# A change to a kernel

A Trainium2 kernel in raw Bass. Each change is traced through the code before it is run; then its result is given, and at the end why.

## The inputs

From the reference program:

~~~python
kernel_name = 'mk_hybrid_d2_jaxref_r8_2f9783'
~~~

The reference program's inputs, by name, type and shape:

~~~text
L0_attn_a_x: float32 [4, 512, 128]
L0_attn_a_w_qkv: float32 [128, 384]
L0_attn_a_w_proj: float32 [128, 128]
L0_attn_a_q_gamma: float32 [8]
L0_attn_a_q_beta: float32 [8]
L0_attn_a_k_gamma: float32 [8]
L0_attn_a_k_beta: float32 [8]
L0_attn_b_W_dq: float32 [128, 32]
L0_attn_b_W_uq: float32 [32, 128]
L0_attn_b_W_dkv: float32 [128, 32]
L0_attn_b_W_uk: float32 [32, 128]
L0_attn_b_W_uv: float32 [32, 128]
L0_attn_b_W_o: float32 [128, 128]
L0_ffn_Wqkv: float32 [6, 128, 3072]
L0_ffn_q_scale: float32 [6, 64]
L0_ffn_k_scale: float32 [6, 64]
L0_ffn_Wo: float32 [6, 1024, 128]
L0_ffn_ln_g: float32 [6, 128]
L0_ffn_ln_b: float32 [6, 128]
L0_ffn_W1: float32 [6, 128, 682]
L0_ffn_b1: float32 [6, 682]
L0_ffn_W2: float32 [6, 341, 128]
L0_ffn_b2: float32 [6, 128]
L1_attn_a_w_qkv: float32 [128, 384]
L1_attn_a_proj_matrix: float32 [16, 8, 32]
L1_attn_a_w_out: float32 [128, 128]
L1_attn_a_b_out: float32 [128]
L1_attn_b_w_qkv: float32 [3, 16, 8, 128]
L1_attn_b_w_o: float32 [128, 128]
L1_ffn_w_gate: int32 [384, 128]
L1_ffn_w_up: int32 [384, 128]
L1_ffn_w_down: int32 [128, 384]
~~~

## The kernel

This version passes the check below. Parts that the changes do not touch are left out, as marked.

~~~python
import numpy as np
from contextlib import ExitStack
import concourse.bass as bass
from concourse import mybir
from concourse.alu_op_type import AluOpType as ALU
F32 = mybir.dt.float32
BF16 = mybir.dt.bfloat16
I32 = mybir.dt.int32
ACT = mybir.ActivationFunctionType
AX = mybir.AxisListType
P = 128
BATCH, SEQ = 4, 512
TOK = BATCH * SEQ
EPS = 1e-5
DEPTH, HEADS, HD, WIN = 6, 16, 64, 32
INNER = HEADS * HD
QKV = 3 * INNER
FF = int(P * 4 * 2 / 3)
FF_ROWS = [min(P, FF - P * j) for j in range(3)]
UNITS = 4
TB = SEQ // P
SLOTS = UNITS * TB
KEYS = WIN + P
# ... lines 24 to 26 left out
FF_LOADS = 12
NORM_SCALE = 2.0 ** 16
AHEAD = 80
class Events:
    def __init__(self, ctx, nc, name):
        self.sem = ctx.enter_context(nc.semaphore(name))
# ... lines 33 to 35 left out
    def past(self, n):
        self.start += n
class Counts:
    def __init__(self, eng, turn, per_turn):
        self.eng, self.turn, self.per_turn, self.bases = eng, turn, per_turn, {}
    def wait(self, e, n):
        k = self.per_turn[e]
        if k not in self.bases:
            base = self.turn * k
            self.bases[k] = base if isinstance(base, int) else self.eng.snap(base)
        self.eng.wait_ge(e.sem, self.bases[k] + (e.start + n))
# ... lines 47 to 103 left out
def load_and_transpose(core):
    nc, d = core.nc, core.d
    loaded, loaded_id, made, turned, moved = core.events("ld_x", "ld_ident", "consts_made", "x_turned", "x_moved")
    with ExitStack() as ctx:
# ... lines 108 to 114 left out
        def _(pool):
            pool.memset(core.mean_w[:, :], 1.0 / P).then_inc(made.sem, 1)
            pool.memset(core.small[:, EPS_COL:EPS_COL + 1], EPS).then_inc(made.sem, 1)
            pool.memset(core.small[:, LN_UP_COL:LN_UP_COL + 1], float(8.0 * np.log(2.0))).then_inc(made.sem, 1)
# ... lines 119 to 157 left out
def normalise(core, add_z):
# ... lines 159 to 162 left out
    with ExitStack() as ctx:
# ... lines 164 to 177 left out
        def _(dve):
# ... lines 179 to 186 left out
            for b in range(BATCH):
                dve.wait_ge(rstd.sem, rstd.at(b + 1))
                dve.tensor_tensor(z[:, cols[b]], c[:, cols[b]], r[:, cols[b]], ALU.mult).then_inc(done.sem, 1)
        @block.scalar
        def _(act):
            act.preload_act_table_set("natural_log_exp_and_others")
            for b in range(BATCH):
                act.wait_ge(centred.sem, centred.at(b + 1))
                act.activation(q[:, cols[b]], c[:, cols[b]], ACT.Square).then_inc(squared.sem, 1)
# ... lines 196 to 201 left out
    if add_z:
        added.past(BATCH)
    for e in (mean, centred, squared, var, ln, rstd, done):
        e.past(BATCH)
# ... lines 206 to 211 left out
def local_block(core):
    nc, d, x, z, ps = core.nc, core.d, core.x, core.z, core.ps
    ev = core.events
    qk_ready, v_ready, tr_ready, s_ready, pt_ready, pbt_ready, av_ready, wo_ready, ff_mm = ev(
        "qk_ready", "v_ready", "tr_ready", "s_ready", "pt_ready", "pbt_ready", "av_ready", "wo_ready", "ff_mm")
    sq_done, v_kept, q_kept, exp_done, ln_done, inv_done, o_kept, ff_act = ev(
        "sq_done", "v_kept", "q_kept", "exp_done", "ln_done", "inv_done", "o_kept", "ff_act")
    rope_done, ss_done, ssc_done, k_kept, max_done, recip_done, pt_kept, pbt_kept, z_added, ff_dve, tables_done, xs_done, fs_done, shift_done = ev(
        "rope_done", "ss_done", "ssc_done", "k_kept", "max_done", "recip_done", "pt_kept", "pbt_kept", "z_added", "ff_dve", "tables_done", "xs_done", "fs_done", "shift_done")
    sum_done, qkr_done, pn_done, cleared = ev("sum_done", "qkr_done", "pn_done", "cleared")
    ld_wq, ld_scales, ld_wo, ld_ff, ld_tables = ev("ld_wq", "ld_scales", "ld_wo", "ld_ff", "ld_tables")
    per_slot = [qk_ready, tr_ready, s_ready, pt_ready, av_ready, sq_done, q_kept, ln_done, inv_done,
                rope_done, ss_done, ssc_done, k_kept, max_done, recip_done, pt_kept, sum_done, qkr_done, pn_done]
    per_turn = {exp_done: 2 * SLOTS, v_ready: 3 * UNITS, v_kept: 3 * UNITS, pbt_ready: UNITS, wo_ready: UNITS, o_kept: UNITS,
                pbt_kept: UNITS, z_added: UNITS, ff_mm: 9, ff_act: 7, ff_dve: 6, xs_done: 1, fs_done: 1}
    for e in per_slot:
        per_turn[e] = SLOTS
    owner = {}
    for e in (qk_ready, v_ready, tr_ready, s_ready, pt_ready, pbt_ready, av_ready, wo_ready, ff_mm):
        owner[e] = "pe"
    for e in (sq_done, v_kept, q_kept, exp_done, ln_done, inv_done, o_kept, ff_act):
        owner[e] = "act"
    for e in (rope_done, ss_done, ssc_done, k_kept, max_done, recip_done, pt_kept, pbt_kept, z_added, ff_dve, xs_done, fs_done):
        owner[e] = "dve"
    for e in (sum_done, qkr_done, pn_done):
        owner[e] = "pool"
# ... lines 238 to 254 stand in the diff
    def start_ahead(eng, who):
        for e, w in owner.items():
            if w == who:
                eng.sem_inc(e.sem, AHEAD - (behind[e] if e in behind else 0))
# ... lines 259 to 265 stand in the diff
        wo = sb("wo", [P, INNER // P, P])
        w1 = sb("w1", [P, 2 * FF])
        w2 = sb("w2", [P, 3, P])
        ffc = sb("ffc", [P, 16])
        scales = sb("scales", [P, 2, 2, 2, HD // 2])
        base = sb("base", [P, 2, TB, 2 * HD])
        rope = sb("rope", [P, 2, TB, 2 * HD])
        bandf = sb("bandf", [P, 4 * KEYS])
        band = sb("band", [P, 4 * KEYS], BF16)
        xs = sb("xs", [P, WIN + SEQ])
        xtail = sb("xtail", [P, TB, WIN])
        sq = sb("sq", [P, 2, 512])
        ra = sb("ra", [P, 2, 512])
        rb = sb("rb", [P, 2, 512])
        qkr = sb("qkr", [P, 2, 512])
        ssq = sb("ssq", [P, 2, 8])
        inv = sb("inv", [P, 2, 8])
        qt = sb("qt", [P, 2, 256])
        kz = sb("kz", [P, 4, WIN + SEQ])
        pr = sb("pr", [P, 2, 4, KEYS])
        neg = sb("neg", [P, 2, 4])
        den = sb("den", [P, 2, 4])
        rden = sb("rden", [P, 2, 4])
        pn = sb("pn", [P, 2, 4, P])
        pb = sb("pb", [P, 2, 4, TB, WIN])
# ... lines 291 to 293 left out
        vs = sb("vs", [P, UNITS, TB, 256])
        vc = sb("vc", [P, UNITS, 256])
        ot = sb("ot", [P, 2, 512])
        fs = sb("fs", [P, SEQ])
        fc = sb("fc", [P, SEQ])
        fq = sb("fq", [P, SEQ])
        fr = sb("fr", [P, SEQ])
        fx = sb("fx", [P, SEQ])
        fh = sb("fh", [P, SEQ])
# ... lines 303 to 305 left out
        @block.sync
        def _(sp):
            sp.dma_start(base[:, 0, :, :], d["rope_straight"].rearrange("p (t c) -> p t c", t=TB)).then_inc(ld_tables.sem, 16)
            sp.dma_start(base[:, 1, :, :], d["rope_crossed"].rearrange("p (t c) -> p t c", t=TB)).then_inc(ld_tables.sem, 16)
            sp.dma_start(bandf[:, :], d["band"]).then_inc(ld_tables.sem, 16)
            sp.dma_start(quad[:, :], d["quadrant"]).then_inc(ld_tables.sem, 16)
            with sp.Fori(0, DEPTH) as l:
                turn = Turn(sp, l, 0)
                sp.wait_ge(ld_wq.sem, l * 16 + 16 + ld_wq.start)
                turn.wait(v_ready, -3 * UNITS * BATCH)
                turn.wait(qk_ready, -SLOTS * BATCH)
                sp.dma_start(wq[:, bass.ds(l % 2, 1), :], d["L0_ffn_Wqkv"][bass.ds(l, 1), :, :].rearrange("l p c -> p l c")).then_inc(ld_wq.sem, 16)
                sp.wait_ge(tables_done.sem, l * 2 + (tables_done.start + 3))
                for s, name in enumerate(("L0_ffn_q_scale", "L0_ffn_k_scale")):
                    row = d[name][bass.ds(l, 1), :]
                    for e in range(2):
                        half = row[:, e * 32:e * 32 + 32].to_broadcast([P, 32])
                        sp.dma_start(scales[:, 0, s, e, :], half).then_inc(ld_scales.sem, 16)
# ... lines 324 to 330 stand in the diff
                sp.dma_start(w2[0:FF_ROWS[2], 2, :], w2d[:, 2 * P:FF, :].rearrange("l p c -> p (l c)")).then_inc(ld_ff.sem, 16)
                for col, name in enumerate(("L0_ffn_ln_g", "L0_ffn_ln_b", "L0_ffn_b2")):
                    sp.dma_start(ffc[:, col:col + 1], d[name][bass.ds(l, 1), :].rearrange("l p -> p l")).then_inc(ld_ff.sem, 16)
                for half in range(2):
                    for j in range(3):
                        rows = FF_ROWS[j]
                        at = half * FF + j * P
                        sp.dma_start(ffc[0:rows, 3 + 3 * half + j:4 + 3 * half + j],
                                     d["L0_ffn_b1"][bass.ds(l, 1), at:at + rows].rearrange("l p -> p l")).then_inc(ld_ff.sem, 16)
        @block.gpsimd
        def _(pool):
            start_ahead(pool, "pool")
            pool.sem_inc(ld_wq.sem, 16)
            pool.sem_inc(ld_ff.sem, 16)
            pool.memset(w1[:, :], 0.0).then_inc(cleared.sem, 1)
            pool.memset(w2[:, :, :], 0.0).then_inc(cleared.sem, 1)
            pool.memset(ffc[:, :], 0.0).then_inc(cleared.sem, 1)
            pool.memset(kz[:, :, :], 0.0).then_inc(cleared.sem, 1)
# ... lines 349 to 351 left out
            pool.wait_ge(cleared.sem, cleared.at(CLEARED))
            def slot(turn, s, whole):
                sr = item(s, 1, whole)
                if sr is not None:
                    turn.wait(sum_done, sr + 1)
                    turn.wait(inv_done, sr + 1)
                    turn.wait(tr_ready, sr - 1)
                    pool.tensor_tensor(qkr[:, sr % 2, :].rearrange("p (h c) -> p h c", h=8),
                                       ra[:, sr % 2, :].rearrange("p (h c) -> p h c", h=8),
                                       inv[:, sr % 2, :, None].to_broadcast([P, 8, HD]), ALU.mult).then_inc(qkr_done.sem, 1)
                sc = item(s, LAG_PT, whole)
                if sc is not None:
                    g, t = divmod(sc, TB)
                    turn.wait(recip_done, sc + 1)
                    turn.wait(exp_done, 2 * sc + 2)
                    turn.wait(pt_ready, sc - 1)
                    pool.tensor_tensor(pn[:, sc % 2, :, :], pr[:, sc % 2, :, 0:P],
                                       rden[:, sc % 2, :, None].to_broadcast([P, 4, P]), ALU.mult)
                    if t == 0:
                        turn.wait(pbt_ready, g - 1)
                    pool.tensor_tensor(pb[:, g % 2, :, t, :], pr[:, sc % 2, :, P:KEYS],
                                       rden[:, sc % 2, :, None].to_broadcast([P, 4, WIN]), ALU.mult).then_inc(pn_done.sem, 1)
                if whole and s < SLOTS:
                    turn.wait(rope_done, s + 1)
                    pool.tensor_tensor(ra[:, s % 2, :], ra[:, s % 2, :], rb[:, s % 2, :], ALU.add).then_inc(sum_done.sem, 1)
            with pool.Fori(0, DEPTH) as l:
                with pool.Fori(0, BATCH) as b:
                    turn = Turn(pool, l, b)
                    for s in range(TURN_SLOTS):
                        slot(turn, s, True)
            turn = Turn(pool, DEPTH, 0)
            for s in range(TURN_SLOTS):
                slot(turn, s, False)
        @block.tensor
        def _(pe):
# ... lines 387 to 396 stand in the diff
                    turn.wait(k_kept, ss + 1)
                    for half in range(2):
                        bank = ps[:, SS[half], :]
                        turn.wait(exp_done, 2 * ss - 1 + half)
                        pe.matmul(bank[:, 0:2 * KEYS], core.ident16[:, :], band[:, 0 if st == 0 else 2 * KEYS:][:, 0:2 * KEYS], start=True, stop=False, skip_group_check=True)
                        for hh in range(2):
                            last = pe.matmul(bank[:, hh * KEYS:hh * KEYS + KEYS], qt[:, ss % 2, half * P:half * P + P],
                                             kz[:, 2 * half + hh, st * P:st * P + KEYS], start=False, stop=hh == 1, skip_group_check=True)
                    last.then_inc(s_ready.sem, 1)
                if fresh and s == 0:
                    turn.wait(xs_done, 1)
                    pe.wait_ge(ld_wq.sem, l * 16 + (ld_wq.start + 32))
                    turn.wait(ff_dve, -3)
                if fresh:
                    turn.wait(sq_done, s)
# ... lines 412 to 424 stand in the diff
                    turn.wait(q_kept, s - 1 if whole else 0)
                    turn.wait(k_kept, s - 1 if whole else 0)
                    for h in range(4):
                        last = pe.matmul(TR0[:, h * WIN:h * WIN + WIN], pb[96:P, gg % 2, h, :, :].rearrange("p t c -> p (t c)"), core.ident[96:P, 96:P], start=True, stop=True)
                    last.then_inc(pbt_ready.sem, 1)
# ... lines 430 to 436 stand in the diff
                        for k in range(2):
                            tt = 2 * t + k
                            last = pe.matmul(PJ1[:, k * 256:k * 256 + 256], xs[:, tt * P:tt * P + P], wv, start=True, stop=True)
                    else:
                        last = pe.matmul(PJ1[:, 0:256], xtail[:, :, :].rearrange("p t c -> p (t c)"), wv, start=True, stop=True)
                    last.then_inc(v_ready.sem, 1)
                if s in WO_GROUP and (whole or WO_GROUP[s] < 0):
                    gg = WO_GROUP[s]
                    turn.wait(o_kept, gg + 1)
                    if gg == 0:
                        pe.wait_ge(ld_wo.sem, l * 16 + (ld_wo.start + 16))
                    if whole:
                        turn.wait(v_kept, 3 * g + 3)
                    turn.wait(z_added, gg)
# ... lines 451 to 457 stand in the diff
                    turn.wait(k_kept, sr)
                    if sv is not None and sv % TB == 3:
                        turn.wait(pbt_kept, sv // TB + 1)
                    if sr == 0:
                        turn.wait(ff_dve, 0)
# ... lines 463 to 469 stand in the diff
                    for h in range(4):
                        last = pe.transpose(TR1[:, h * P:h * P + P], pn[:, sc % 2, h, :], core.ident[:, :])
                    last.then_inc(pt_ready.sem, 1)
                if sv is not None:
                    gg, tt = divmod(sv, TB)
                    turn.wait(pt_kept, sv + 1)
                    turn.wait(v_kept, 3 * gg + (3 if tt == 3 else tt // 2 + 1))
                    if tt == 0:
                        turn.wait(o_kept, gg)
                    for h in range(4):
                        half = 64 * (h % 2)
                        last = pe.matmul(ps[half:half + 64, PO[h // 2], tt * P:tt * P + P], vs[:, gg % UNITS, tt, h * HD:h * HD + HD],
                                         pt[:, sv % 2, h * P:h * P + P], start=tt == 0, stop=False, skip_group_check=True)
                    if tt == 3:
                        turn.wait(pbt_kept, gg + 1)
                        for h in range(4):
                            half = 64 * (h % 2)
# ... lines 487 to 507 stand in the diff
                        turn.wait(ff_act, 5 + j)
                        pe.matmul((PJ0, PJ1, TR0)[j][0:rows, :], w1[:, j * P:j * P + rows], fh[:, :], start=True, stop=True).then_inc(ff_mm.sem, 1)
                    turn.wait(ff_dve, 4)
                    for j in range(3):
                        if j == 2:
                            turn.wait(ff_dve, 5)
                        last = pe.matmul(PJ1, w2[0:FF_ROWS[j], j, :], fm[0:FF_ROWS[j], j, :], start=j == 0, stop=j == 2)
                    last.then_inc(ff_mm.sem, 1)
            with pe.Fori(0, DEPTH) as l:
                with pe.Fori(0, BATCH) as b:
# ... lines 518 to 544 stand in the diff
                    act.activation(inv[:, sr % 2, :], ssq[:, sr % 2, :], ACT.Ln, scale=NORM_SCALE).then_inc(ln_done.sem, 1)
                    turn.wait(ln_done, sr + 1)
                    act.activation(inv[:, sr % 2, :], inv[:, sr % 2, :], ACT.Exp, scale=-0.5, bias=core.small[:, LN_UP_COL:LN_UP_COL + 1]).then_inc(inv_done.sem, 1)
                    gv, tv = divmod(sr, TB)
                    if tv < 3:
                        turn.wait(v_ready, 3 * gv + tv + 1)
                        if tv < 2:
# ... lines 552 to 558 stand in the diff
                    act.activation(pt[:, sc % 2, :], TR1, ACT.Copy).then_inc(pt_kept.sem, 1)
                if s in O_GROUP and (whole or O_GROUP[s] < 0):
                    gg = O_GROUP[s]
                    turn.wait(av_ready, 4 * gg + 4)
                    turn.wait(wo_ready, gg)
                    act.activation(ot[:, :, :], ps[:, PO[0]:PO[1] + 1, :], ACT.Copy).then_inc(o_kept.sem, 1)
                if whole and s < SLOTS:
# ... lines 566 to 572 stand in the diff
                    turn.wait(recip_done, ss - 1)
                    for h in range(4):
                        last = act.activation(pr[:, ss % 2, h, :], ps[:, SS[h // 2], (h % 2) * KEYS:(h % 2) * KEYS + KEYS], ACT.Exp,
# ... lines 576 to 586 stand in the diff
                    for j in range(3):
                        turn.wait(ff_mm, 3 + j)
                        rows = FF_ROWS[j]
                        act.activation(gl[0:rows, j, :], (PJ0, PJ1, TR0)[j][0:rows, :], ACT.Gelu, bias=ffc[0:rows, 6 + j:7 + j]).then_inc(ff_act.sem, 1)
                    act.preload_act_table_set("natural_log_exp_and_others")
            with act.Fori(0, DEPTH) as l:
# ... lines 593 to 602 stand in the diff
            dve.tensor_scalar(to[64:P, at + 1:at + SEQ], z[64:P, bass.ds(col, SEQ - 1)], 1.0, None, ALU.mult).then_inc(sem, 1)
        def tails(dve):
            dve.tensor_copy(xtail[:, :, :], xs[:, WIN:].rearrange("p (t c) -> p t c", t=TB)[:, :, P - WIN:]).then_inc(xs_done.sem, 1)
        @block.vector
# ... lines 607 to 613 stand in the diff
            dve.wait_ge(shift_done.sem, shift_done.at(1))
            tails(dve)
# ... lines 616 to 624 stand in the diff
                    turn.wait(s_ready, sr - 2)
                    for e in range(2):
# ... lines 627 to 642 stand in the diff
                    turn.wait(av_ready, 4 * gg)
                    dve.tensor_tensor(pbt[:, :, :, :], TR0[:, 0:4 * WIN].rearrange("p (h c) -> p h c", h=4)[:, :, None, :].to_broadcast([P, 4, TB, WIN]),
                                      quad[:, None, :, None].to_broadcast([P, 4, TB, WIN]), ALU.mult).then_inc(pbt_kept.sem, 1)
                if whole and s < SLOTS:
                    turn.wait(sq_done, s + 1)
                    turn.wait(qkr_done, s - 1)
                    both = PJ0.rearrange("p (s h c) -> p s h c", s=2, h=4)
                    table = rope[:, 0, t, :].rearrange("p (s c) -> p s c", s=2)[:, :, None, :].to_broadcast([P, 2, 4, HD])
                    dve.tensor_tensor(ra[:, s % 2, :].rearrange("p (s h c) -> p s h c", s=2, h=4), both, table, ALU.mult)
                    halves = PJ0.rearrange("p (s h e c) -> p s h e c", s=2, h=4, e=2)[:, :, :, ::-1, :]
                    tableh = rope[:, 1, t, :].rearrange("p (s e c) -> p s e c", s=2, e=2)[:, :, None, :, :].to_broadcast([P, 2, 4, 2, HD // 2])
                    dve.tensor_tensor(rb[:, s % 2, :].rearrange("p (s h e c) -> p s h e c", s=2, h=4, e=2), halves, tableh, ALU.mult).then_inc(rope_done.sem, 1)
                if s in WO_GROUP and (whole or WO_GROUP[s] < 0):
                    gg = WO_GROUP[s]
                    turn.wait(z_added, gg)
                    turn.wait(wo_ready, gg + 1)
                    row = bass.ds(before if gg < 0 else b * SEQ, SEQ)
                    dve.tensor_tensor(z[:, row], z[:, row], PJ1, ALU.add).then_inc(z_added.sem, 1)
                if whole and s < SLOTS:
                    turn.wait(inv_done, s - 1)
                    dve.tensor_reduce(ssq[:, s % 2, :], sq[:, s % 2, :].rearrange("p (h c) -> p h c", h=8), AX.X, ALU.add).then_inc(ss_done.sem, 1)
                    turn.wait(ss_done, s + 1)
                    dve.tensor_scalar(ssq[:, s % 2, :], ssq[:, s % 2, :], 1e-24, None, ALU.max).then_inc(ssc_done.sem, 1)
                if ss is not None:
# ... lines 667 to 679 stand in the diff
                        shifted(dve, xs, WIN, (b + 1) % BATCH, shift_done.sem)
                        dve.wait_ge(shift_done.sem, turn.turn + (shift_done.start + 2))
                        tails(dve)
                if s == TURN_SLOTS - 1:
                    for j in range(3):
                        rows = FF_ROWS[j]
                        turn.wait(ff_mm, 6 + j)
# ... lines 687 to 693 stand in the diff
                for k in range(2):
                    dve.tensor_tensor(rope[:, k, :, :], base[:, k, :, :],
                                      scales[:, k, :, :, :].rearrange("p s e c -> p (s e c)")[:, None, :].to_broadcast([P, TB, 2 * HD]), ALU.mult).then_inc(tables_done.sem, 1)
# ... lines 697 to 712 stand in the diff
    ld_wq.past(16 + 16 * DEPTH)
    ld_scales.past(128 * DEPTH)
    ld_wo.past(16 * DEPTH)
    ld_ff.past(16 + 16 * FF_LOADS * DEPTH)
    ld_tables.past(64)
def swiglu(core, first):
    nc, d, x, z, ps = core.nc, core.d, core.x, core.z, core.ps
    ld_w, floated, scaled, turned, kept = core.events("sw_ld", "sw_floated", "sw_scaled", "sw_turned", "sw_kept")
    gate_mm, up_mm, y_mm, silu_done, h_done, added = core.events("sw_gate", "sw_up", "sw_y", "sw_silu", "sw_h", "sw_added")
    T = 3
    per_turn = {gate_mm: T, up_mm: T, silu_done: T, h_done: T, y_mm: 1, added: 1}
    if first:
        core.sw = core.sb(core.ctx, "sw", [P, 3, T, P])
    w = core.sw
    if first:
        with ExitStack() as ctx:
            wi = core.sb(ctx, "wi", [P, 3, T, P], I32)
            wf = core.sb(ctx, "wf", [P, 3, T, P])
# ... lines 731 to 737 left out
            def _(dve):
# ... lines 739 to 741 left out
                dve.tensor_scalar(wf[:, :, :, :], wf[:, :, :, :], float(np.float32(1.0 / 127.0)), None, ALU.mult).then_inc(scaled.sem, 1)
# ... lines 743 to 752 left out
    for e in per_turn:
        e.past(AHEAD)
    with ExitStack() as ctx:
# ... lines 756 to 759 left out
        def _(pe):
            for e in (gate_mm, up_mm, y_mm):
                pe.sem_inc(e.sem, AHEAD)
            with pe.Fori(0, BATCH) as b:
                turn = Counts(pe, b, per_turn)
                zb = z[:, bass.ds(b * SEQ, SEQ)]
# ... lines 766 to 776 left out
        def _(act):
            act.sem_inc(silu_done.sem, AHEAD)
            act.preload_act_table(ACT.Silu)
            with act.Fori(0, BATCH) as b:
                turn = Counts(act, b, per_turn)
# ... lines 782 to 786 left out
        def _(dve):
            dve.sem_inc(h_done.sem, AHEAD)
            dve.sem_inc(added.sem, AHEAD)
            with dve.Fori(0, BATCH) as b:
                turn = Counts(dve, b, per_turn)
                for t in range(T):
# ... lines 793 to 795 left out
                    dve.tensor_tensor(sh[:, t, :], sg[:, t, :], ps[:, T + t, :], ALU.mult).then_inc(h_done.sem, 1)
                turn.wait(y_mm, 1)
                xb = x[:, bass.ds(b * SEQ, SEQ)]
                dve.tensor_tensor(xb, xb, ps[:, 2 * T, :], ALU.add).then_inc(added.sem, 1)
    for e, k in per_turn.items():
        e.past(BATCH * k)
# ... lines 802 to 808 left out
def small_attention(core, kind):
# ... lines 810 to 840 left out
    per_turn = {e: k for es in owner.values() for e, k in es.items()}
    for e in per_turn:
        e.past(AHEAD)
    loads = 2 * PARTS * PARTS
    per_turn[ld_stack] = 16 * loads
    per_turn[ld_m] = 16 * PARTS
    with ExitStack() as ctx:
# ... lines 848 to 869 left out
        with ExitStack() as prep:
# ... lines 871 to 908 left out
            def _(dve):
                dve.wait_ge(ld_w.sem, ld_w.at(16 * n_ld))
                if kind == "norm":
# ... lines 912 to 914 left out
                    dve.tensor_scalar(mean[:, :, :], mean[:, :, :], 1.0 / SD, None, ALU.mult).then_inc(prep_dve.sem, 1)
# ... lines 916 to 918 left out
                    dve.tensor_scalar(gb[:, 0:2], gb[:, 0:2], scale, None, ALU.mult).then_inc(prep_dve.sem, 1)
# ... lines 920 to 944 left out
            ld_w.past(16 * n_ld)
            prep_dve.past({"norm": 4, "latent": 1, "plain": 6}[kind])
            prep_pe.past(5 if kind == "plain" else 0)
            prep_pool.past(6)
        block = ctx.enter_context(nc.Block())
        @block.sync
        def _(sp):
            with sp.Fori(0, BATCH) as b:
                turn = Counts(sp, b, per_turn)
# ... lines 954 to 963 left out
        def _(pe):
            for e in owner["pe"]:
                pe.sem_inc(e.sem, AHEAD)
            with pe.Fori(0, BATCH) as b:
                turn = Counts(pe, b, per_turn)
# ... lines 969 to 1040 left out
        def _(act):
            for e in owner["act"]:
                act.sem_inc(e.sem, AHEAD)
            act.preload_act_table_set("natural_log_exp_and_others")
            with act.Fori(0, BATCH) as b:
                turn = Counts(act, b, per_turn)
                if kind == "norm":
                    turn.wait(proj_mm, 1)
                    turn.wait(cut_done, 0)
                    act.activation(x1[:, :, :], ps[:, 0:2, :], ACT.Square).then_inc(proj_act.sem, 1)
# ... lines 1051 to 1088 left out
        def _(dve):
            for e in owner["dve"]:
                dve.sem_inc(e.sem, AHEAD)
            with dve.Fori(0, BATCH) as b:
                turn = Counts(dve, b, per_turn)
                turn.wait(proj_mm, 0)
                dve.tensor_scalar(hb[:, :], z[:, bass.ds(b * SEQ, SEQ)], 1.0, None, ALU.mult).then_inc(row_kept.sem, 1)
# ... lines 1096 to 1098 left out
                if kind == "norm":
                    turn.wait(proj_act, 3)
                    dve.tensor_tensor(x1[:, :, :], ps[:, 0:2, :], xf[:, :, :], ALU.mult).then_inc(qk_normed.sem, 1)
# ... lines 1102 to 1135 left out
                for gg in range(SG):
                    turn.wait(recip_done, gg + 1)
                    dve.tensor_tensor(on[:, gg % 2, :], ou[:, gg % 2, :], rr[:, gg % 2, :], ALU.mult).then_inc(out_normed.sem, 1)
                turn.wait(y_mm, 1)
                xb = x[:, bass.ds(b * SEQ, SEQ)]
                dve.tensor_tensor(xb, xb, ps[:, 7, :], ALU.add).then_inc(added.sem, 1)
    for e, k in per_turn.items():
        e.past(BATCH * k)
def linear_attention(core):
# ... lines 1145 to 1157 left out
    per_turn = {e: k for es in owner.values() for e, k in es.items()}
    for e in per_turn:
        e.past(AHEAD)
    KV_BANK, SUM_BANK = 2, 3
    with ExitStack() as ctx:
# ... lines 1163 to 1175 left out
        fr = sb("fr", [P, 2, SEQ])
# ... lines 1177 to 1200 left out
        def _(pe):
            for e in owner["pe"]:
                pe.sem_inc(e.sem, AHEAD)
            pe.wait_ge(ld_w.sem, ld_w.at(160))
            pe.wait_ge(prep_dve.sem, prep_dve.at(1))
            with pe.Fori(0, BATCH) as b:
                turn = Counts(pe, b, per_turn)
# ... lines 1208 to 1249 left out
        def _(act):
            for e in owner["act"]:
                act.sem_inc(e.sem, AHEAD)
            act.preload_act_table_set("natural_log_exp_and_others")
            act.wait_ge(prep_pool.sem, prep_pool.at(2))
            with act.Fori(0, BATCH) as b:
                turn = Counts(act, b, per_turn)
# ... lines 1257 to 1259 left out
                for i in range(TILES):
# ... lines 1261 to 1263 left out
                    act.activation(fr[:, i % 2, :], ps[:, 4 + i % 4, :], ACT.Relu).then_inc(exp_done.sem, 1)
# ... lines 1265 to 1275 left out
        def _(dve):
            for e in owner["dve"]:
                dve.sem_inc(e.sem, AHEAD)
            dve.wait_ge(ld_w.sem, ld_w.at(160))
            dve.wait_ge(prep_pool.sem, prep_pool.at(4))
            dve.tensor_tensor(feat_w[:, :, :], pm[:, None, :].to_broadcast([P, SH, 32]),
                              hoc[:, :, None].to_broadcast([P, SH, 32]), ALU.mult).then_inc(prep_dve.sem, 1)
            with dve.Fori(0, BATCH) as b:
                turn = Counts(dve, b, per_turn)
                turn.wait(proj_mm, 0)
                dve.tensor_scalar(hb[:, :], z[:, bass.ds(b * SEQ, SEQ)], 1.0, None, ALU.mult).then_inc(row_kept.sem, 1)
# ... lines 1287 to 1289 left out
                for i in range(TILES):
# ... lines 1291 to 1294 left out
                    dve.scalar_tensor_tensor(feats[:, i, :], fe[:, i % 2, :], 1.0, fr[:, i % 2, :], ALU.min, ALU.add).then_inc(feat_done.sem, 1)
                turn.wait(kv_mm, 1)
                turn.wait(out_mm, 0)
                dve.tensor_tensor(kv[:, :, :], ps[:, KV_BANK, :].rearrange("p (g c) -> p g c", g=SG),
                                  own[:, None, :].to_broadcast([P, SG, P]), ALU.mult).then_inc(kv_kept.sem, 1)
                for g in range(SG):
                    turn.wait(recip_done, g + 1)
                    dve.tensor_tensor(on[:, g % 2, :], ou[:, g % 2, :], rr[:, g % 2, :], ALU.mult).then_inc(out_normed.sem, 1)
                turn.wait(y_mm, 1)
                xb = x[:, bass.ds(b * SEQ, SEQ)]
                dve.scalar_tensor_tensor(xb, ps[:, KV_BANK, :], cols[:, 0:1], xb, ALU.add, ALU.add).then_inc(added.sem, 1)
    for e, k in per_turn.items():
        e.past(BATCH * k)
    ld_w.past(160)
    prep_pool.past(4)
    prep_dve.past(1)
# ... lines 1311 to 1353 left out
~~~

## The check

Each version is built for the chip and then run in the instruction-level simulator with its race detector on. The run must end, and the outputs must be finite and agree with the reference within bounds. A version can fail by a data race, a semaphore race, a deadlock, NaN or inf, wrong values, a read of memory that it has not written, or a refusal by the build. The simulator fills memory that was never written with NaN and refuses most reads of bytes that still belong to an earlier tile. The race detector takes semaphore waits and drains, with what follows from them, as order. Queue order serves between TensorE's matmuls and transposes, except in the row-tile case below; on another engine it does not order a compute instruction's write after an earlier compute instruction's read, whatever the distance. It also counts as data races, when nothing orders them, two engines on one PSUM bank and 32-partition quadrant, reads included; two matmuls from different row tiles of one tiling mode into one bank and quadrant; and two Pool instructions in which different Q7 cores both read or both write the same 16 partitions, the cores being counted from each operand's start partition. A wait on an engine's compute instruction covers its earlier compute instructions. Most reads of SBUF or PSUM bytes last written under another tensor's name are refused, padding included.

## Change 1, to the kernel above

~~~diff
--- before.py
+++ after.py
@@ -238,17 +238,17 @@
     for e in owner:
         e.past(AHEAD)
     TURN_SLOTS = SLOTS + 2
-    CLEARED = 7 + 9
+    CLEARED = 7 + 11
     LAG_TR, LAG_KEEP, LAG_S, LAG_PT, LAG_AV = 1, 2, 3, 4, 5
     O_GROUP = {9: 0, 13: 1, 17: 2, 4: -1}
     WO_GROUP = {11: 0, 15: 1, 3: -2, 7: -1}
     behind = {s_ready: 1, max_done: 1, exp_done: 2, recip_done: 1, pn_done: 2, pt_ready: 2, pt_kept: 3,
               av_ready: 3, pbt_ready: 1, pbt_kept: 1, o_kept: 1, wo_ready: 2, z_added: 2}
-    def item(s, lag, whole):
+    def item(s, lag, whole, rest=True):
         k = s - lag
         if 0 <= k < SLOTS:
             return k if whole else None
-        if k < 0 and k + TURN_SLOTS < SLOTS:
+        if rest and k < 0 and k + TURN_SLOTS < SLOTS:
             return k + TURN_SLOTS - SLOTS
         return None
     PJ0, PJ1, TR0, TR1, SS, PO = ps[:, 0, :], ps[:, 1, :], ps[:, 2, :], ps[:, 3, :], (4, 5), (6, 7)
@@ -259,7 +259,7 @@
     def Turn(eng, l, b):
         return Counts(eng, l * BATCH + b, per_turn)
     def ff_weights(eng, turn):
-        eng.wait_ge(ld_ff.sem, (turn.turn + (BATCH - 1)) // BATCH * (16 * FF_LOADS) + (ld_ff.start + 16))
+        eng.wait_ge(ld_ff.sem, (turn.turn + (BATCH - 2)) // BATCH * (16 * FF_LOADS) + (ld_ff.start + 16))
     with ExitStack() as ctx:
         sb = lambda *a: core.sb(ctx, *a)
         wq = sb("wq", [P, 2, QKV])
@@ -324,7 +324,7 @@
                         sp.dma_start(scales[:, 1, s, 1 - e, :], half).then_inc(ld_scales.sem, 16)
                 turn.wait(wo_ready, 0)
                 sp.dma_start(wo[:, :, :], d["L0_ffn_Wo"][bass.ds(l, 1), :, :].rearrange("l (k p) c -> p (l k) c", p=P)).then_inc(ld_wo.sem, 16)
-                turn.wait(ff_dve, 6)
+                turn.wait(ff_dve, 12)
                 sp.dma_start(w1[:, :], d["L0_ffn_W1"][bass.ds(l, 1), :, :].rearrange("l p c -> p (l c)")).then_inc(ld_ff.sem, 16)
                 w2d = d["L0_ffn_W2"][bass.ds(l, 1), :, :]
                 sp.dma_start(w2[:, 0:2, :], w2d[:, 0:2 * P, :].rearrange("l (k p) c -> p (l k) c", p=P)).then_inc(ld_ff.sem, 16)
@@ -387,10 +387,10 @@
             start_ahead(pe, "pe")
             pe.wait_ge(cleared.sem, cleared.at(CLEARED))
             pe.wait_ge(tables_done.sem, tables_done.at(3))
-            def slot(turn, s, whole, l, lp):
+            def slot(turn, s, whole, stats, l, lp):
                 g, t = divmod(s, TB)
                 fresh = whole and s < SLOTS
-                ss = item(s, LAG_S, whole)
+                ss = item(s, LAG_S, whole, stats)
                 if ss is not None:
                     st = ss % TB
                     turn.wait(q_kept, ss + 1)
@@ -412,13 +412,22 @@
                     turn.wait(rope_done, s)
                     rhs = wq[:, bass.ds(lp, 1), 0:2 * INNER].rearrange("p l (s c) -> p (l s) c", s=2)[:, :, g * 256:g * 256 + 256]
                     pe.matmul(PJ0.rearrange("p (s c) -> p s c", s=2), xs[:, WIN + t * P:WIN + t * P + P], rhs, start=True, stop=True).then_inc(qk_ready.sem, 1)
+                if s == TURN_SLOTS - 2:
+                    ff_weights(pe, turn)
+                    turn.wait(ff_act, 1)
+                    turn.wait(sq_done, SLOTS if whole else 0)
+                    turn.wait(rope_done, SLOTS if whole else 0)
+                    for j in range(2):
+                        if j == 1:
+                            turn.wait(ff_act, 3)
+                        pe.matmul((PJ0, PJ1)[j], w1[:, FF + j * P:FF + j * P + P], fh[:, :], start=True, stop=True).then_inc(ff_mm.sem, 1)
                 if s == TURN_SLOTS - 1:
                     turn.wait(q_kept, SLOTS if whole else 0)
                     turn.wait(k_kept, SLOTS if whole else 0)
                     turn.wait(pbt_kept, UNITS - 1 if whole else 0)
                     rows = FF_ROWS[2]
                     pe.matmul(TR0[0:rows, :], w1[:, FF + 2 * P:2 * FF], fh[:, :], start=True, stop=True).then_inc(ff_mm.sem, 1)
-                sv = item(s, LAG_AV, whole)
+                sv = item(s, LAG_AV, whole, stats)
                 if sv is not None and sv % TB == 3:
                     gg = sv // TB
                     turn.wait(pn_done, sv + 1)
@@ -430,7 +439,7 @@
                 if fresh and t < 3:
                     if t == 0:
                         turn.wait(z_added, g - 2)
-                        turn.wait(ff_dve, 1 if g == 3 else 0)
+                        turn.wait(ff_dve, 2 if g == 3 else 0)
                     turn.wait(v_kept, 3 * g + t)
                     wv = wq[:, bass.ds(lp, 1), 2 * INNER + g * 256:2 * INNER + g * 256 + 256].rearrange("p l c -> p (l c)")
                     if t < 2:
@@ -451,7 +460,7 @@
                     for k in range(2):
                         last = pe.matmul(PJ1, wo[:, 2 * (gg % UNITS) + k, :], ot[:, k, :], start=k == 0, stop=k == 1)
                     last.then_inc(wo_ready.sem, 1)
-                sr = item(s, LAG_TR, whole)
+                sr = item(s, LAG_TR, whole, stats)
                 if sr is not None:
                     turn.wait(qkr_done, sr + 1)
                     turn.wait(q_kept, sr)
@@ -463,7 +472,7 @@
                     for j in range(4):
                         last = pe.transpose(TR0[:, j * P:j * P + P], qkr[:, sr % 2, j * P:j * P + P], core.ident[:, :])
                     last.then_inc(tr_ready.sem, 1)
-                sc = item(s, LAG_PT, whole)
+                sc = item(s, LAG_PT, whole, stats)
                 if sc is not None:
                     turn.wait(pn_done, sc + 1)
                     turn.wait(pt_kept, sc)
@@ -487,21 +496,14 @@
                             ends = ps[half:half + 64, PO[h // 2], :].rearrange("p (t c) -> p t c", t=TB)[:, :, P - WIN:]
                             last = pe.matmul(ends, vc[:, gg % UNITS, h * HD:h * HD + HD], pbt[:, h, :, :], start=False, stop=True, skip_group_check=True)
                     last.then_inc(av_ready.sem, 1)
-                if s == 11:
+                if s == 11 and stats:
                     turn.wait(z_added, 1 if whole else 0)
                     turn.wait(fs_done, 1)
                     pe.matmul(PJ1, core.mean_w[:, :], fs[:, :], start=True, stop=True).then_inc(ff_mm.sem, 1)
-                if s == 15:
+                if s == 15 and stats:
                     turn.wait(z_added, 2 if whole else 0)
-                    turn.wait(ff_act, 1)
+                    turn.wait(ff_act, 2)
                     pe.matmul(PJ1, core.mean_w[:, :], fq[:, :], start=True, stop=True).then_inc(ff_mm.sem, 1)
-                if s == TURN_SLOTS - 2:
-                    ff_weights(pe, turn)
-                    turn.wait(sq_done, SLOTS if whole else 0)
-                    turn.wait(rope_done, SLOTS if whole else 0)
-                    turn.wait(ff_act, 4)
-                    for j in range(2):
-                        pe.matmul((PJ0, PJ1)[j], w1[:, FF + j * P:FF + j * P + P], fh[:, :], start=True, stop=True).then_inc(ff_mm.sem, 1)
                 if s == TURN_SLOTS - 1:
                     for j in range(3):
                         rows = FF_ROWS[j]
@@ -518,27 +520,33 @@
                     turn = Turn(pe, l, b)
                     lp = l % 2
                     for s in range(TURN_SLOTS):
-                        slot(turn, s, True, l, lp)
+                        slot(turn, s, True, True, l, lp)
             turn = Turn(pe, DEPTH, 0)
             for s in range(TURN_SLOTS):
-                slot(turn, s, False, None, None)
+                slot(turn, s, False, True, None, None)
+            turn = Turn(pe, DEPTH, 1)
+            turn.wait(ff_mm, 0)
+            pe.sem_inc(ff_mm.sem, 2)
+            for s in range(TURN_SLOTS - 2, TURN_SLOTS):
+                slot(turn, s, False, False, None, None)
         @block.scalar
         def _(act):
             start_ahead(act, "act")
             act.preload_act_table_set("natural_log_exp_and_others")
             act.wait_ge(cleared.sem, cleared.at(CLEARED))
-            def slot(turn, s, whole):
-                sr = item(s, LAG_KEEP, whole)
+            def slot(turn, s, whole, stats):
+                sr = item(s, LAG_KEEP, whole, stats)
                 if sr is not None:
                     turn.wait(tr_ready, sr + 1)
                     turn.wait(s_ready, sr - 1)
                     act.activation(qt[:, sr % 2, :], TR0[:, 0:256], ACT.Copy).then_inc(q_kept.sem, 1)
-                if s == TURN_SLOTS - 2:
+                if s == TURN_SLOTS - 2 and stats:
                     turn.wait(ff_mm, 2)
+                    turn.wait(ff_dve, 2)
                     act.activation(fr[:, :], PJ1, ACT.Ln, bias=core.small[:, EPS_COL:EPS_COL + 1]).then_inc(ff_act.sem, 1)
-                    turn.wait(ff_act, 2)
+                    turn.wait(ff_act, 3)
                     act.activation(fr[:, :], fr[:, :], ACT.Exp, scale=-0.5).then_inc(ff_act.sem, 1)
-                sr = item(s, 1, whole)
+                sr = item(s, 1, whole, stats)
                 if sr is not None:
                     turn.wait(ssc_done, sr + 1)
                     turn.wait(qkr_done, sr - 1)
@@ -552,7 +560,7 @@
                             act.activation(vs[:, gv, 2 * tv:2 * tv + 2, :], PJ1.rearrange("p (t c) -> p t c", t=2), ACT.Copy).then_inc(v_kept.sem, 1)
                         else:
                             act.activation(vc[:, gv, :], PJ1[:, 0:256], ACT.Copy).then_inc(v_kept.sem, 1)
-                sc = item(s, LAG_AV, whole)
+                sc = item(s, LAG_AV, whole, stats)
                 if sc is not None:
                     turn.wait(pt_ready, sc + 1)
                     turn.wait(av_ready, sc - 1)
@@ -566,7 +574,7 @@
                     turn.wait(qk_ready, s + 1)
                     turn.wait(ss_done, s - 1)
                     act.activation(sq[:, s % 2, :], PJ0, ACT.Square).then_inc(sq_done.sem, 1)
-                ss = item(s, LAG_S, whole)
+                ss = item(s, LAG_S, whole, stats)
                 if ss is not None:
                     turn.wait(max_done, ss + 1)
                     turn.wait(pn_done, ss - 1)
@@ -576,11 +584,12 @@
                                               bias=neg[:, ss % 2, h:h + 1], accum_out=den[:, ss % 2, h:h + 1])
                         if h % 2:
                             last.then_inc(exp_done.sem, 1)
-                if s == 13:
+                if s == 13 and stats:
+                    turn.wait(ff_dve, 2)
+                    act.activation(fq[:, :], fc[:, :], ACT.Square).then_inc(ff_act.sem, 1)
+                if s == 8:
                     turn.wait(ff_dve, 1)
-                    act.activation(fq[:, :], fc[:, :], ACT.Square).then_inc(ff_act.sem, 1)
-                if s == TURN_SLOTS - 2:
-                    turn.wait(ff_dve, 2)
+                    turn.wait(ff_mm, 0)
                     ff_weights(act, turn)
                     act.activation(fh[:, :], fx[:, :], ACT.Identity, scale=ffc[:, 0:1], bias=ffc[:, 1:2]).then_inc(ff_act.sem, 1)
                 if s == TURN_SLOTS - 1:
@@ -593,10 +602,15 @@
                 with act.Fori(0, BATCH) as b:
                     turn = Turn(act, l, b)
                     for s in range(TURN_SLOTS):
-                        slot(turn, s, True)
+                        slot(turn, s, True, True)
             turn = Turn(act, DEPTH, 0)
             for s in range(TURN_SLOTS):
-                slot(turn, s, False)
+                slot(turn, s, False, True)
+            turn = Turn(act, DEPTH, 1)
+            slot(turn, 8, False, False)
+            turn.wait(ff_act, 1)
+            act.sem_inc(ff_act.sem, 3)
+            slot(turn, TURN_SLOTS - 1, False, False)
         def shifted(dve, to, at, row, sem):
             col = row * SEQ
             dve.tensor_scalar(to[0:64, at:at + SEQ], z[0:64, bass.ds(col, SEQ)], 1.0, None, ALU.mult)
@@ -607,7 +621,7 @@
         def _(dve):
             start_ahead(dve, "dve")
             for nought in (ps[:, 3, :], ps[:, PO[0]:PO[1] + 1, :], vs[:, UNITS - 1, :, :], vc[:, UNITS - 1, :], qt[:, 1, :],
-                           pr[:, 0, :, :], rden[:, 0, :], pb[:, 1, :, :, :], ot[:, :, :]):
+                           fc[:, :], fr[:, :], pr[:, 0, :, :], rden[:, 0, :], pb[:, 1, :, :, :], ot[:, :, :]):
                 dve.memset(nought, 0.0).then_inc(cleared.sem, 1)
             dve.wait_ge(cleared.sem, cleared.at(CLEARED))
             shifted(dve, xs, WIN, 0, shift_done.sem)
@@ -616,9 +630,9 @@
             dve.sem_inc(tables_done.sem, 2)
             dve.wait_ge(ld_tables.sem, ld_tables.at(64))
             dve.tensor_copy(band[:, :], bandf[:, :]).then_inc(tables_done.sem, 1)
-            def slot(turn, s, whole, b, before):
+            def slot(turn, s, whole, stats, b, before, two_before):
                 t = s % TB
-                sr = item(s, LAG_KEEP, whole)
+                sr = item(s, LAG_KEEP, whole, stats)
                 if sr is not None:
                     st = sr % TB
                     turn.wait(q_kept, sr + 1)
@@ -627,16 +641,19 @@
                         rows = slice(64 * e, 64 * e + 64)
                         last = dve.tensor_copy(kz[rows, e::2, WIN + st * P:WIN + st * P + P], TR0[rows, 256:512].rearrange("p (k c) -> p k c", k=2))
                     last.then_inc(k_kept.sem, 1)
-                ss = item(s, LAG_S, whole)
+                ss = item(s, LAG_S, whole, stats)
                 if ss is not None:
                     turn.wait(s_ready, ss + 1)
                     turn.wait(exp_done, 2 * ss - 2)
                     scores = ps[:, SS[0]:SS[1] + 1, 0:2 * KEYS].rearrange("p a (h c) -> p a h c", h=2)
                     dve.tensor_reduce(neg[:, ss % 2, :].rearrange("p (a h) -> p a h", a=2), scores, AX.X, ALU.max, negate=True).then_inc(max_done.sem, 1)
-                if s == 12:
+                if s == 1:
+                    turn.wait(ff_act, 0)
+                    dve.tensor_tensor(fx[:, :], fc[:, :], fr[:, :], ALU.mult).then_inc(ff_dve.sem, 1)
+                if s == 12 and stats:
                     turn.wait(ff_mm, 1)
                     dve.tensor_tensor(fc[:, :], fs[:, :], PJ1, ALU.subtract).then_inc(ff_dve.sem, 1)
-                sv = item(s, LAG_AV, whole)
+                sv = item(s, LAG_AV, whole, stats)
                 if sv is not None and sv % TB == 3:
                     gg = sv // TB
                     turn.wait(pbt_ready, gg + 1)
@@ -667,13 +684,10 @@
                     turn.wait(exp_done, 2 * ss + 2)
                     turn.wait(pn_done, ss - 1)
                     dve.reciprocal(rden[:, ss % 2, :], den[:, ss % 2, :]).then_inc(recip_done.sem, 1)
-                if s == 8:
+                if s == 8 and stats:
                     turn.wait(z_added, 0)
-                    turn.wait(ff_mm, 0)
                     shifted(dve, fs, 0, (b + (BATCH - 1)) % BATCH if whole else BATCH - 1, fs_done.sem)
                 if s == TURN_SLOTS - 2:
-                    turn.wait(ff_act, 3)
-                    dve.tensor_tensor(fx[:, :], fc[:, :], fr[:, :], ALU.mult).then_inc(ff_dve.sem, 1)
                     if whole:
                         turn.wait(v_ready, 3 * UNITS)
                         turn.wait(qk_ready, SLOTS)
@@ -687,7 +701,7 @@
                         turn.wait(ff_act, 5 + j)
                         dve.scalar_tensor_tensor(fm[0:rows, j, :], (PJ0, PJ1, TR0)[j][0:rows, :], ffc[0:rows, 3 + j:4 + j], gl[0:rows, j, :], ALU.add, ALU.mult).then_inc(ff_dve.sem, 1)
                     turn.wait(ff_mm, 9)
-                    row = bass.ds(before, SEQ)
+                    row = bass.ds(two_before, SEQ)
                     dve.scalar_tensor_tensor(z[:, row], PJ1, ffc[:, 2:3], z[:, row], ALU.add, ALU.add).then_inc(ff_dve.sem, 1)
             with dve.Fori(0, DEPTH) as l:
                 dve.wait_ge(ld_scales.sem, l * 128 + (ld_scales.start + 128))
@@ -697,16 +711,22 @@
                 with dve.Fori(0, BATCH) as b:
                     turn = Turn(dve, l, b)
                     before = ((b + (BATCH - 1)) % BATCH) * SEQ
+                    two_before = ((b + (BATCH - 2)) % BATCH) * SEQ
                     for s in range(TURN_SLOTS):
                         if s == 0:
                             dve.wait_ge(tables_done.sem, l * 2 + (tables_done.start + 5))
-                        slot(turn, s, True, b, before)
+                        slot(turn, s, True, True, b, before, two_before)
             turn = Turn(dve, DEPTH, 0)
             for s in range(TURN_SLOTS):
-                slot(turn, s, False, None, (BATCH - 1) * SEQ)
+                slot(turn, s, False, True, None, (BATCH - 1) * SEQ, (BATCH - 2) * SEQ)
+            turn = Turn(dve, DEPTH, 1)
+            slot(turn, 1, False, False, None, None, (BATCH - 1) * SEQ)
+            turn.wait(ff_dve, 1)
+            dve.sem_inc(ff_dve.sem, 1)
+            slot(turn, TURN_SLOTS - 1, False, False, None, None, (BATCH - 1) * SEQ)
     turns = DEPTH * BATCH
     for e, k in per_turn.items():
-        e.past(turns * k + (k if e in (ff_mm, ff_act, ff_dve, xs_done, fs_done) else 0))
+        e.past(turns * k + (k if e in (xs_done, fs_done) else 2 * k if e in (ff_mm, ff_act, ff_dve) else 0))
     shift_done.past(1 + turns)
     tables_done.past(3 + 2 * DEPTH)
     cleared.past(CLEARED)
~~~

### Trace

1. The hunks.
   - `CLEARED` goes from 7+9 to 7+11. `item` gains `rest`. `ff_weights` uses `BATCH - 2`.
   - SP's wait before the `w1` load goes from `ff_dve` 6 to 12.
   - PE: `slot` gains `stats`. The two-matmul block (PJ0, PJ1) of s = 16 moves earlier in the slot with waits `ff_act` 1 and 3. The PJ1 guard for g = 3 becomes `ff_dve` 2. Slots 11 and 15 run only with `stats`, and slot 15 waits `ff_act` 2. A tail turn (DEPTH, 1) is added.
   - ACT: `fh` moves to s = 8. The `fr` Ln waits `ff_dve` 2. `fq` runs only with `stats`. A tail turn is added.
   - DVE: `fc` and `fr` are memset. `fx` moves to s = 1. `fs` loses its `ff_mm` 0 wait. The z update uses `two_before`. A tail turn is added.
   - The end counts of `ff_mm`, `ff_act` and `ff_dve` become two extra turns.

2. Constants: SLOTS = 16, TURN_SLOTS = 18, and turn number = l*4+b. `Counts.wait` waits for `turn * per_turn + e.start + n`. `for e in owner: e.past(AHEAD)` makes start include 80, and `start_ahead` adds 80 less `behind[e]`. An event not in `behind` therefore begins exactly at start.

3. Clears. The DVE list had nine entries (bank 3, PO, vs, vc, qt, pr, rden, pb, ot) and gains `fc` and `fr`, so 11. Pool's share of 7 is unchanged. `fx` at turn 0 thus reads written zeros, after `cleared.at(CLEARED)`.

4. Order of counts in a turn.
   - `ff_mm`: mean 1 (s = 11), variance 2 (s = 15), 3 and 4 (s = 16), 5 to 9 (s = 17).
   - `ff_act`: `fh` 1, `fq` 2, Ln 3, Exp 4, Gelu 5 to 7.
   - `ff_dve`: `fx` 1, `fc` 2, `fm` 3 to 5, z 6.
   - The per-turn figures 9, 7 and 6 hold, and each renumbered wait names the right event.

5. Are the weights of the right layer in use? At turns 0 and 1, `(0+2)//4` and `(1+2)//4` give 0, so the zeroed weights serve and z gains 0. Turn 2 gives 1, which is layer 0, acting on row 0 through `two_before`. SP loads layer l after `ff_dve` 12, the end of turn 4l+1, which is the last use of layer l-1. Turn 24 gives 26//4 = 6 and turn 25 gives 27//4 = 6, both satisfied. Row 0 is finished at turn 4l+2 s = 17, and `xs` for the next layer reads it at turn 4l+3 s = 16. This agrees.

6. `fs` without its `ff_mm` 0 wait: does the write at s = 8 race the old readers? PE's mean matmul was covered by DVE's own `turn.wait(ff_mm, 9)` in the previous turn. DVE's `fc` instruction, which reads `fs`, is covered by `turn.wait(ff_act, 0)` at s = 1, since ACT waited `ff_dve` 2 before `fq`. Closed.

7. `fc` is written at s = 12 after `fx` read it at s = 1 on the same engine, and queue order alone does not serve. The write waits `ff_mm` 1. PE's mean matmul waits `fs_done` 1, an increment of DVE at s = 8, later than `fx`. That closes it. `fr` is rewritten at s = 16 after `turn.wait(ff_dve, 2)`, later than `fx`. `fx` is rewritten after `ff_act` 0, later than the old `fh`. `fh` is rewritten after `ff_mm` 0, later than the matmuls that read it.

8. The moved PE block at s = 16 of a whole turn. PJ0 is free after `sq_done` 16 and `rope_done` 16, both produced at s = 15. PJ1 waits `ff_act` 3, the Ln that reads the variance. ACT reaches that Ln after q_kept item 14 (`tr_ready` 15, from PE s = 15), `ff_mm` 2 (PE s = 15) and `ff_dve` 2. Nothing there needs a later PE instruction, so there is no cycle. The Trainium skill states that TensorE, ScalarE and VectorE may not touch the same bank and quadrant together; the waits above separate them.

9. Turn 24, `whole` False. PE's waits `sq_done` 0 and `rope_done` 0 mean start + 24*16 = start + 384. ACT increments `sq_done` only under `if whole and s < SLOTS`, that is 24*16 = 384 times. Met exactly.

10. Turn 25: does the same line still hold? `turn = Turn(pe, DEPTH, 1)` gives turn number 6*4+1 = 25. PE waits `ff_mm` 0, which is start + 225. Turns 0 to 24 supply 25*9 = 225, so it is met, and `sem_inc(ff_mm.sem, 2)` stands in for mean and variance. Then `slot(turn, 16, False, False, ...)` runs: every `item` is None, and the s = 16 block follows.
   - `ff_weights` is met. `ff_act` 1 comes from ACT's `slot(turn, 8, False, False)`, whose waits are `ff_dve` 1 (DVE's tail slot 1), `ff_mm` 0 and `ff_weights`.
   - Next is `turn.wait(sq_done, SLOTS if whole else 0)`, that is start + 25*16 = start + 400.

11. Could anything lift `sq_done` to start + 400? It is not in `behind`, so it begins at start. The 24 whole turns bring it to start + 384. Turn 24 on ACT is not whole and adds none. ACT's tail turn adds only to `ff_act`. The closing `e.past(turns * k + ...)` adds 24*16 for this event, agreeing with 384. The shortfall is 16, and no printed instruction supplies it.

12. The lines after it have the same fault. `rope_done` 0 is also start + 400 against 384. At s = 17, `q_kept` 0 and `k_kept` 0 ask start + 400, and `pbt_kept` 0 asks start + 100 after beginning one behind. Turn 24 finishes only the leftover items of turn 23, so these stop at the base of turn 24.

13. Consequence: PE halts in the tail before its PJ0 matmul. ACT's tail slot 17 waits `ff_mm` 3 and stops. DVE's tail slot 17 waits `ff_act` 5 or `ff_mm` 6 and stops. The block cannot end.

14. The tail's manual increments: `turn.wait(ff_act, 1)` before `sem_inc(ff_act.sem, 3)` and `turn.wait(ff_dve, 1)` before `sem_inc(ff_dve.sem, 1)` order each one behind the same engine's own last increment. No semaphore race shows there.

15. Weighing: the steady-state turns trace clean, with reuse of `fc`, `fr` and `PJ1` closed by the lines named. The fault certain on every schedule is in the first `local_block`, at turn 25, where PE waits for `sq_done` at start + 400 and the semaphore stops at start + 384. The forecast is a hang.

Verdict before the run: it deadlocks (chance of passing: 3 in 100).

### Result

The version deadlocked.

~~~text
DeadlockException: Deadlock detected!
simulate(): machine quiescent with 9 timeline(s) still parked — deadlock:
  Core 0: ACT waits for PE, PE waits for ACT.
  The program has branches, so an instruction said to be still to come may never run.
  Core 0: ACT is stuck at I-3283 (Activation, kernel.py:599): ff_mm (Sem147) is 307 and must be >= 308. PE I-2691 (Matmult, kernel.py:423) would add 1, but comes 1 instruction after I-2690, where PE is stuck; 33 more instructions would add to it.
  Core 0: PE is stuck at I-2690 (EventSemaphore, just before kernel.py:423): sq_done (Sem148) is 464 and must be >= 480. ACT I-6684 (EventSemaphore) would add 80, but comes 151 instructions after I-3283, where ACT is stuck; 16 more instructions would add to it.
  Core 0: PL is stuck at I-3920 (EventSemaphore, just after kernel.py:372): barrier_Pool_Activation_PE_DVE_SP_gather (Sem96) is 1 and must be >= 4. SP I-4003 (Drain, just before kernel.py:905) would add 1, but comes 1 instruction after I-3918, where SP is stuck; 66 more instructions would add to it.
  Core 0: SP is stuck at I-3918 (EventSemaphore): barrier_Pool_Activation_PE_DVE_SP_release (Sem97) is 0 and must be >= 1. PL I-3921 (EventSemaphore) would add 4, but comes 1 instruction after I-3920, where PL is stuck; 16 mor
~~~

## Trying a fix

Steps 10 to 12 found it. `sq_done` is 464 = 80 + 384 where 480 = 80 + 400 is asked, so PE stops at turn 25; ACT's 307 against 308 on `ff_mm` follows. All five base waits need turn 24's base there; the cut message names only the first.

~~~diff
--- before.py
+++ after.py
@@ -416,6 +416,6 @@
                     ff_weights(pe, turn)
                     turn.wait(ff_act, 1)
-                    turn.wait(sq_done, SLOTS if whole else 0)
-                    turn.wait(rope_done, SLOTS if whole else 0)
+                    turn.wait(sq_done, SLOTS if whole else 0 if stats else -SLOTS)
+                    turn.wait(rope_done, SLOTS if whole else 0 if stats else -SLOTS)
                     for j in range(2):
                         if j == 1:
@@ -423,7 +423,7 @@
                         pe.matmul((PJ0, PJ1)[j], w1[:, FF + j * P:FF + j * P + P], fh[:, :], start=True, stop=True).then_inc(ff_mm.sem, 1)
                 if s == TURN_SLOTS - 1:
-                    turn.wait(q_kept, SLOTS if whole else 0)
-                    turn.wait(k_kept, SLOTS if whole else 0)
-                    turn.wait(pbt_kept, UNITS - 1 if whole else 0)
+                    turn.wait(q_kept, SLOTS if whole else 0 if stats else -SLOTS)
+                    turn.wait(k_kept, SLOTS if whole else 0 if stats else -SLOTS)
+                    turn.wait(pbt_kept, UNITS - 1 if whole else 0 if stats else -UNITS)
                     rows = FF_ROWS[2]
                     pe.matmul(TR0[0:rows, :], w1[:, FF + 2 * P:2 * FF], fh[:, :], start=True, stop=True).then_inc(ff_mm.sem, 1)
~~~

At turn 25 the four slot events now ask start + 384 and `pbt_kept` start + 96, all reached by turn 24. The banks stay guarded: `ff_dve` 5 of turn 24 frees PJ0 and TR0, and `ff_act` 1 follows `fx`, hence the last PJ1 read. The tail's increments complete 9, 7 and 6, so the end counts hold. The remaining risk is a race that the deadlock hid; a pass is likely. Chance of passing: 85 in 100.

The patched version passed the check.

The run confirms that lowering the five base waits lets the tail turn end, and that no race lay hidden behind the deadlock; it was not run on a chip. The patch cures the fault. It gives up no overlap and no part of the change: at turn 25 each wait asks again what PE already waited for in turn 24. No run tested either hunk alone, and the code shows no further place to mend.

## Why change 1 failed

The rule, from the code of `Counts.wait`: a wait whose value, the turn base plus `start` and `n`, lies above all that its event can reach while the waiting engine stands still is never met. Before the change the only drain turn was turn 24, whose base equals the total that the 24 whole turns supply, so a literal 0 was exact there; `pbt_kept`, which begins one behind, reaches it with turn 24's leftover item.

A chip would hang too, by the code: the semaphore never reaches the value (not run).

The trace in hindsight. The cause was the right one, and steps 10 and 11 decided it. Only the last clause of step 11 is too wide: the message names a later ACT instruction that would add 80 to `sq_done`, but it comes after the one at which ACT waits for PE. Step 12's further waits are real blocks as well, and the patched version lowers them with the first.

Step 13's halt of ACT is borne out by the message. Its DVE part is not in the printed message; by the code `turn.wait(ff_mm, 6 + j)` comes first there.

Step 3's Pool share of 7 rests partly on left-out lines. Steps 3 to 9 and 14 concern code that the patch leaves at the same values, and the patched version passed with it.

To carry over. When a drain turn is added after a counted loop, recompute every wait in the reused body at the new turn number, `turn * per_turn + start + n`, against the total its producer really increments. A literal 0 that was met in the first drain turn is one whole turn too high in the second where the first only brings the event to its own base; `ff_mm` 0 still holds at turn 25, because turn 24 adds its full 9.
